# A change to a kernel

A Trainium2 kernel in raw Bass. Each change is traced through the code before it is run; then its result is given, and at the end why.

## The inputs

From the reference program:

~~~python
kernel_name = 'mk_recurrent_d1_jaxref_r8_241f96'
_drawn_inputs = setup_inputs
def setup_inputs(seed: int=0):
    np.random.seed(seed)
    _w = jnp.asarray
    def _L0_attn_setup():
        import jax, jax.numpy as jnp
        import numpy as np
        H = 512
        D = H // 4
        key = jax.random.key(seed)
        k1, k2, k3, k4, k5 = jax.random.split(key, 5)
        x = jax.random.normal(k1, (4, 512, H), dtype=jnp.float32)
        s_in = 1.0 / np.sqrt(H)
        Wqkv = jax.random.normal(k2, (H, 3 * D), dtype=jnp.float32) * s_in
        bqkv = jax.random.normal(k3, (3 * D,), dtype=jnp.float32) * 0.01
        Wo = jax.random.normal(k4, (D, H), dtype=jnp.float32) * (1.0 / np.sqrt(D))
        bo = jax.random.normal(k5, (H,), dtype=jnp.float32) * 0.01
        return {'x': x, 'Wqkv': Wqkv, 'bqkv': bqkv, 'Wo': Wo, 'bo': bo}
    _L0_attn_in = _L0_attn_setup()
    def _L0_ffn_setup():
        import jax, jax.numpy as jnp
        import numpy as np
        H = 512
        I = 1792
        G = 128
        def dequant(q, s, g=G):
            O, In = q.shape
            return (q.reshape(O, In // g, g).astype(s.dtype) * s[:, :, None]).reshape(O, In)
        key = jax.random.key(seed)
        ks = jax.random.split(key, 7)
        x = jax.random.normal(ks[0], (2, 256, H), dtype=jnp.float32)
        def mk_qlinear(kq, ksc, out_d, in_d):
            q = jax.random.randint(kq, (out_d, in_d), -8, 8, dtype=jnp.int32)
            s = jax.random.uniform(ksc, (out_d, in_d // G), dtype=jnp.float32, minval=0.005, maxval=0.02)
            return (q, s)
        gate_q, gate_s = mk_qlinear(ks[1], ks[2], I, H)
        up_q, up_s = mk_qlinear(ks[3], ks[4], I, H)
        down_q, down_s = mk_qlinear(ks[5], ks[6], H, I)
        return {'x': x, 'gate_q': gate_q, 'gate_s': gate_s, 'up_q': up_q, 'up_s': up_s, 'down_q': down_q, 'down_s': down_s}
    _L0_ffn_in = _L0_ffn_setup()
    _d = {'L0_attn_x': _L0_attn_in['x'], 'L0_attn_Wqkv': _L0_attn_in['Wqkv'], 'L0_attn_bqkv': _L0_attn_in['bqkv'], 'L0_attn_Wo': _L0_attn_in['Wo'], 'L0_attn_bo': _L0_attn_in['bo'], 'L0_ffn_gate_q': _L0_ffn_in['gate_q'], 'L0_ffn_gate_s': _L0_ffn_in['gate_s'], 'L0_ffn_up_q': _L0_ffn_in['up_q'], 'L0_ffn_up_s': _L0_ffn_in['up_s'], 'L0_ffn_down_q': _L0_ffn_in['down_q'], 'L0_ffn_down_s': _L0_ffn_in['down_s']}
    _x0 = _d['L0_attn_x']
    _d['L0_attn_x'] = jax.random.normal(jax.random.fold_in(jax.random.key(seed), 1), (1, 2048, 512), dtype=_x0.dtype)
    del _x0
    return _d
def setup_inputs(seed=0):
    import zlib
    import numpy as np
    out = dict(_drawn_inputs(seed))
    spreads = {}
    factors = {'L0_attn_bo': 2.688}
    for name, (base, spread) in spreads.items():
        noise = np.random.default_rng([zlib.crc32(name.encode()), seed]).standard_normal(out[name].shape)
        drawn = base * np.exp(spread * noise) if base else spread * noise
        out[name] = jnp.asarray(drawn.astype(out[name].dtype))
    for name, factor in factors.items():
        out[name] = (out[name] * factor).astype(out[name].dtype)
    return out
~~~

## The kernel

This version passes the check below. Parts that the changes do not touch are left out, as marked.

~~~python
from contextlib import ExitStack
import concourse.bass as bass
from concourse import mybir
F32 = mybir.dt.float32
F16 = mybir.dt.float16
BF16 = mybir.dt.bfloat16
I32 = mybir.dt.int32
ALU = mybir.AluOpType
ACT = mybir.ActivationFunctionType
AX_X = mybir.AxisListType.X
AX_XY = mybir.AxisListType.XY
ABSMAX = bass.bass_isa.ReduceOp.absmax
P = 128
ROWS = 2048
HID = 512
D = HID // 4
INNER = 1792
LN_EPS = 1e-5
HT = HID // P
OT = INNER // P
RT = ROWS // P
CHUNK = 512
NC = ROWS // CHUNK
TPC = CHUNK // P
HALF = 1024
NH = ROWS // HALF
X_EXP = 11
X_SCALE = float(2 ** X_EXP)
PROB_EXP = 8
SHIFT_EXP = 22
# ... lines 31 to 33 left out
SCALE_BITS = float((127 + 14 + 127) << 23)
INVERSE_BITS = float((127 + 127) << 23)
FULL = [("g", 0), ("u", 0), ("y", 0), ("g", 1), ("u", 1), ("y", 1),
        ("g", 2), ("u", 2), ("y", 2), ("g", 3), ("u", 3), ("y", 3)]
OPEN = [x for x in FULL if x[0] != "y"]
ACT_DRAINS = [("g", 0), ("u", 0), ("y", 1), ("y", 2), ("y", 3)]
DVE_DRAINS = [x for x in FULL if x not in ACT_DRAINS]
RING = 4
STEPS = NH * OT
MAX_ITEMS = [2, 1, 1, 2, 1, 0, 1, 1, 1, 1, 1, 2, 1, 1, 0, 0]
SHIFT_AT = 13
INVERT_AT = 4
OUT_AT = 12
LAG = 3
def before(step, of, opening):
    if isinstance(step, int) and step <= 2:
        return opening * step
    return (step - 2) * of + 2 * opening
def slot_of(step, at):
    if isinstance(step, int) and step < 2:
        return (step * len(OPEN) + at + 2) % (RING - 1)
    return at % RING
def products_before(step):
    return before(step, len(FULL), len(OPEN))
def act_drains_before(step):
    return before(step, len(ACT_DRAINS), 2)
def dve_drains_before(step):
    return before(step, len(DVE_DRAINS), 6)
def build(nc, x, xT, wqkv, bqkv, wo, bo, gate_q, gate_s, up_q, up_s, down_q, down_s, outT):
    ctx = ExitStack()
    with ctx:
        def sb(name, shape, dt, scope=ctx):
            return scope.enter_context(nc.sbuf_tensor(name, shape, dt))
        def pb(name, shape, dt, scope=ctx):
            return scope.enter_context(nc.psum_tensor(name, shape, dt))
        def sem(name):
            return ctx.enter_context(nc.semaphore(name))
# ... lines 71 to 74 left out
        attnT = sb("attnT", [P, HT, ROWS], F32)
# ... lines 76 to 78 left out
        gate_dq = sb("gate_dq", [P, OT, HT], F32)
        up_dq = sb("up_dq", [P, OT, HT], F32)
# ... lines 81 to 100 left out
        ysum = sb("ysum", [P, HT, ROWS], F32)
# ... lines 102 to 144 left out
        g32 = sb("g32", [P, 2, HALF], F32, ffn)
        u32 = sb("u32", [P, 2, HALF], F32, ffn)
        silu32 = sb("silu32", [P, HALF], F32, ffn)
        h32 = sb("h32", [P, 2, HALF], F32, ffn)
        h16 = sb("h16", [P, 2, 2, HALF], F16, ffn)
        x_res = sb("x_res", [P, HT, HALF], F32, ffn)
# ... lines 151 to 162 left out
        ffn_ps = pb("ffn_ps", [P, RING, 2, CHUNK], F32)
        names = """weights_landed wo_landed scales_landed residual_landed int4_landed
# ... lines 165 to 169 left out
            exp32_done exp16_done p_lo_ready pv_product p_summed sum_hi_ready sum_split sum_spread
            sum_inverted o_copied o_scaled o32_ready o_hi_ready o_lo_ready attn_product attn_stored
            dve_small ysum_zeroed ffn_product act_drained dve_drained silu_done h_ready h_hi_ready
            h_lo_ready y_added final_silu final_scaled final_ready""".split()
        s = {n: sem(n) for n in names}
        x_landed = [sem(f"x_landed_{c}") for c in range(NC)]
        def first(n):
            return isinstance(n, int) and n == 0
        block = ctx.enter_context(nc.Block())
        @block.sync
        def _(sp):
            xv = x.rearrange("(t p) h -> p t h", p=P)
            for c in range(NC):
                if c == 1:
                    sp.wait_ge(s["weights_landed"], 16)
                    sp.wait_ge(s["wo_landed"], 16)
                if c:
                    sp.wait_ge(x_landed[c - 1], 16)
                sp.dma_start(x_rows[:, c * TPC:(c + 1) * TPC, :],
                             xv[:, c * TPC:(c + 1) * TPC, :]).then_inc(x_landed[c], 16)
            xTv = xT.rearrange("(j p) r -> p j r", p=P)
            outv = outT.rearrange("(j p) r -> p j r", p=P)
            sp.wait_ge(s["attn_stored"], NC * HT)
            for half in range(NH):
                rows = slice(half * HALF, (half + 1) * HALF)
                if half:
                    sp.wait_ge(s["out_stored"], 16 * half * HT)
                sp.dma_start(x_res[:], xTv[:, :, rows]).then_inc(s["residual_landed"], 16)
                for j in range(HT):
                    sp.wait_ge(s["final_ready"], half * HT + j + 1)
                    sp.dma_start(outv[:, j, rows], x_res[:, j, :]).then_inc(s["out_stored"], 16)
            sp.wait_ge(s["out_stored"], 16 * NH * HT)
        @block.gpsimd
        def _(pool):
            nc.gpsimd.memset(ident[:], 0.0).then_inc(s["identity_zeroed"], 1)
            nc.gpsimd.memset(ones16[:], 1.0)
            nc.gpsimd.memset(shift_up[:], float(2 ** SHIFT_EXP)).then_inc(s["consts_ready"], 1)
            pool.wait_ge(s["identity_zeroed"], 1)
            nc.gpsimd.affine_select(out=ident[:], in_=ident[:], compare_op=ALU.not_equal, fill=1.0,
                                    base=0, pattern=[[-1, P]], channel_multiplier=1
                                    ).then_inc(s["identity_ready"], 1)
            pool.wait_ge(s["absmax_ready"], 1)
            nc.gpsimd.partition_all_reduce(absmax_all[:], absmax[:], P, ABSMAX
                                           ).then_inc(s["absmax_spread"], 1)
            for t in range(1, RT):
                if t % TPC == 0 or t == 1:
                    pool.wait_ge(s["moments_ready"], t // TPC + 1)
                if t >= 2 * TPC:
                    pool.wait_ge(s["xn_transposed"], t - 2 * TPC + 1)
                nc.gpsimd.tensor_scalar(xn16[:, t % (2 * TPC), 0, :], x_rows[:, t, :],
                                        x_mul[:, t:t + 1], x_add[:, t:t + 1],
                                        ALU.mult, ALU.add).then_inc(s["xn_hi_ready"], 1)
                if t < 2 * TPC:
                    continue
                pool.wait_ge(s["xn_hi_ready"], t)
                nc.gpsimd.tensor_scalar(x_rows[:, t, :], x_rows[:, t, :],
                                        x_mul[:, t:t + 1], x_add[:, t:t + 1],
                                        ALU.mult, ALU.add).then_inc(s["xn32_ready"], 1)
            for dst, src in ((gate16, gate_q), (up16, up_q), (down16, down_q)):
                pool.dma_start(dst[:], src).then_inc(s["int4_landed"], 16)
            pool.wait_ge(s["xn_lo_ready"], RT)
            nc.gpsimd.memset(ysum[:], 0.0).then_inc(s["ysum_zeroed"], 1)
            def sum_probabilities(n):
                for k in range(1, RT):
                    pool.wait_ge(s["exp32_done"], n * RT + k + 1)
                    if k == 1:
                        if not first(n):
                            pool.wait_ge(s["sum_split"], n)
                        total = p32[:, 0, :]
                    else:
                        pool.wait_ge(s["p_summed"], n * (RT - 1) + k - 1)
                        total = p_sum[:]
                    nc.gpsimd.tensor_tensor(p_sum[:], total, p32[:, k % 4, :], ALU.add
                                            ).then_inc(s["p_summed"], 1)
            sum_probabilities(0)
            with pool.Fori(1, NC) as n:
                sum_probabilities(n)
            def add(t, j, rows, drained):
                pool.wait_ge(s["act_drained"], drained)
                if not (isinstance(t, int) and t == 2):
                    pool.wait_ge(s["y_added"], (t - 3) * 3 + j)
                nc.gpsimd.tensor_tensor(ysum[:, j, rows], ysum[:, j, rows], y_part[:, j - 1, :],
                                        ALU.add).then_inc(s["y_added"], 1)
            def ffn_step(t, parity, half):
                with_y = half is not None
                if with_y:
                    rows = slice(half * HALF, (half + 1) * HALF)
                    add(t, 1, rows, act_drains_before(t) + 3)
                pool.wait_ge(s["h_hi_ready"], t)
                nc.gpsimd.tensor_tensor(h16[:, parity, 1, :], h32[:, parity, :],
                                        h16[:, parity, 0, :], ALU.subtract).then_inc(s["h_lo_ready"], 1)
                if with_y:
                    add(t, 2, rows, act_drains_before(t) + 4)
                    add(t, 3, rows, act_drains_before(t) + 5)
            def final_add(half, j):
                rows = slice(half * HALF, (half + 1) * HALF)
                pool.wait_ge(s["final_scaled"], half * HT + j + 1)
                pool.wait_ge(s["residual_landed"], 16 * (half + 1))
                xr = x_res[:, j, :] if isinstance(j, int) else \
                    x_res[:, bass.ds(j, 1), :].rearrange("p a r -> p (a r)")
                ys = ysum[:, j, rows] if isinstance(j, int) else \
                    ysum[:, bass.ds(j, 1), rows].rearrange("p a r -> p (a r)")
                nc.gpsimd.tensor_tensor(xr, ys, xr, ALU.add).then_inc(s["final_ready"], 1)
            ffn_step(1, 0, None)
            ffn_step(2, 1, 0)
            ffn_step(3, 0, 0)
            with pool.Fori(2, OT // 2) as pair:
                ffn_step(pair * 2, 1, 0)
                ffn_step(pair * 2 + 1, 0, 0)
            ffn_step(OT, 1, 0)
            ffn_step(OT + 1, 0, 0)
            with pool.Fori(0, HT) as j:
                ffn_step(j * 2 + OT + 2, 1, 1)
                ffn_step(j * 2 + OT + 3, 0, 1)
                final_add(0, j)
            with pool.Fori(OT // 2 + 1 + HT, OT) as pair:
                ffn_step(pair * 2, 1, 1)
                ffn_step(pair * 2 + 1, 0, 1)
            rows = slice((NH - 1) * HALF, NH * HALF)
            add(STEPS, 2, rows, act_drains_before(STEPS) + 1)
            add(STEPS, 3, rows, act_drains_before(STEPS) + 2)
            final_add(NH - 1, 0)
            final_add(NH - 1, 1)
        @block.scalar
        def _(act):
            act.dma_start(wqkv32[:], wqkv.rearrange("(i p) f -> p i f", p=P)
# ... lines 296 to 323 left out
            def store_v(c):
# ... lines 325 to 327 left out
                nc.scalar.activation(v16[:, 0, bass.ds(c * TPC, TPC), :],
                                     qkv_ps[:, 2, :].rearrange("p (t d) -> p t d", d=D), ACT.Copy,
                                     scale=qkv_unscale[:, 0:1]).then_inc(s["qkv_hi_ready"], 1)
                nc.scalar.activation(qkv32[:, 2, :], qkv_ps[:, 2, :], ACT.Copy,
                                     scale=qkv_unscale[:, 0:1]).then_inc(s["qkv32_ready"], 1)
# ... lines 333 to 373 left out
            def copy_o(m):
                act.wait_ge(s["pv_product"], (m + 1) * RT)
                if not first(m):
                    act.wait_ge(s["o_scaled"], m)
                nc.scalar.activation(o_raw[:], o_ps[:], ACT.Copy).then_inc(s["o_copied"], 1)
            def add_v_bias(m):
                act.wait_ge(s["o_scaled"], m + 1)
                if not first(m):
                    act.wait_ge(s["o_lo_ready"], m)
                    act.wait_ge(s["attn_product"], m * HT)
                args = dict(bias=bqkv_sc[:, 2:3])
                nc.scalar.activation(o32[:], o_norm[:], ACT.Identity, **args).then_inc(s["o32_ready"], 1)
                nc.scalar.activation(o16[:, 0, :], o_norm[:], ACT.Identity, **args
                                     ).then_inc(s["o_hi_ready"], 1)
            def store_attention(m, j):
                act.wait_ge(s["attn_product"], m * HT + j + 1)
                nc.scalar.activation(attnT[:, j, bass.ds(m * CHUNK, CHUNK)], tail_ps[:], ACT.Identity,
                                     scale=attn_unscale[:, 0:1], bias=bo_col[:, j:j + 1]
                                     ).then_inc(s["attn_stored"], 1)
# ... lines 393 to 404 left out
            with act.Fori(1, NC) as n:
                attention(n, True)
            def drain(t, order, item, dst, scale):
                act.wait_ge(s["ffn_product"], products_before(t) + order.index(item) + 1)
                src = ffn_ps[:, slot_of(t, order.index(item)), :, :]
                nc.scalar.activation(dst.rearrange("p (a b) -> p a b", b=CHUNK), src, ACT.Copy,
                                     scale=scale).then_inc(s["act_drained"], 1)
            def start_sums(t, order, parity, tile):
                if not (isinstance(t, int) and t < 2):
                    act.wait_ge(s["h_ready"], t - 1)
                drain(t, order, ("g", 0), g32[:, parity, :], gate_dq[:, bass.ds(tile, 1), 0])
                drain(t, order, ("u", 0), u32[:, parity, :], up_dq[:, bass.ds(tile, 1), 0])
            def silu_of(t, parity):
                act.wait_ge(s["dve_drained"], dve_drains_before(t + 1) - 1)
                if not first(t):
                    act.wait_ge(s["h_ready"], t)
                nc.scalar.activation(silu32[:], g32[:, parity, :], ACT.Silu).then_inc(s["silu_done"], 1)
            def h_hi(t, parity):
                act.wait_ge(s["h_ready"], t + 1)
                if not (isinstance(t, int) and t < 2):
                    act.wait_ge(s["ffn_product"], products_before(t + 1))
                nc.scalar.activation(h16[:, parity, 0, :], h32[:, parity, :], ACT.Copy
                                     ).then_inc(s["h_hi_ready"], 1)
            def y_drain(t, order, tile, j):
                if not (isinstance(t, int) and t == 2):
                    act.wait_ge(s["y_added"], (t - 3) * 3 + j)
                drain(t, order, ("y", j), y_part[:, j - 1, :], down_dq[:, j, bass.ds(tile, 1)])
            def ffn_step(t, parity, tile, y_tile):
                start_sums(t, FULL, parity, tile)
                y_drain(t, FULL, y_tile, 1)
                h_hi(t - 1, 1 - parity)
                y_drain(t, FULL, y_tile, 2)
                silu_of(t, parity)
                y_drain(t, FULL, y_tile, 3)
            def final_silu(half, j):
                rows = slice(half * HALF, (half + 1) * HALF)
                nc.scalar.activation(ysum[:, bass.ds(j, 1), rows], ysum[:, bass.ds(j, 1), rows],
                                     ACT.Silu).then_inc(s["final_silu"], 1)
            copy_o(NC - 1)
            act.wait_ge(s["p_summed"], NC * (RT - 1))
            start_sums(0, OPEN, 0, 0)
            add_v_bias(NC - 1)
            silu_of(0, 0)
            start_sums(1, OPEN, 1, 1)
            for j in range(2):
                store_attention(NC - 1, j)
            h_hi(0, 0)
            for j in range(2, HT):
                store_attention(NC - 1, j)
            silu_of(1, 1)
            ffn_step(2, 0, 2, 0)
            ffn_step(3, 1, 3, 1)
# ... lines 457 to 459 left out
            ffn_step(OT, 0, 0, OT - 2)
            ffn_step(OT + 1, 1, 1, OT - 1)
            with act.Fori(0, HT) as j:
                act.wait_ge(s["y_added"], 3 * OT)
                act.wait_ge(s["dve_drained"], dve_drains_before(OT + 1) + 1)
                final_silu(0, j)
                ffn_step(j * 2 + OT + 2, 0, j * 2 + 2, j * 2)
                ffn_step(j * 2 + OT + 3, 1, j * 2 + 3, j * 2 + 1)
            with act.Fori(OT // 2 + 1 + HT, OT) as pair:
                ffn_step(pair * 2, 0, pair * 2 - OT, pair * 2 - OT - 2)
                ffn_step(pair * 2 + 1, 1, pair * 2 + 1 - OT, pair * 2 - OT - 1)
            h_hi(STEPS - 1, 1)
            for i, j in enumerate((2, 3)):
                act.wait_ge(s["y_added"], (STEPS - 3) * 3 + j)
                act.wait_ge(s["ffn_product"], products_before(STEPS) + i + 1)
                nc.scalar.activation(y_part[:, j - 1, :].rearrange("p (a b) -> p a b", b=CHUNK),
                                     ffn_ps[:, j, :, :], ACT.Copy, scale=down_dq[:, j, OT - 2:OT - 1]
                                     ).then_inc(s["act_drained"], 1)
            for j in range(HT):
                act.wait_ge(s["dve_drained"], dve_drains_before(STEPS) + 2 + j + 1)
                final_silu(NH - 1, j)
        @block.vector
        def _(dve):
            small = [0]
            def chain(op):
                small[0] += 1
                op.then_inc(s["dve_small"], 1)
                dve.wait_ge(s["dve_small"], small[0])
            def statistics(c):
                dve.wait_ge(x_landed[c], 16)
                for t in range(c * TPC, (c + 1) * TPC):
                    last = nc.vector.bn_stats(bn6[:, t, :], x_rows[:, t, :])
                last.then_inc(s["stats_ready"], 1)
# ... lines 493 to 543 left out
            def reduce_scores(n, item):
                dve.wait_ge(s["max_product"], n * RT + item + 1)
                nc.vector.reduce_max(max_parts[:, item % 4, item // 4:item // 4 + 1],
                                     max_ps[:, item % 2, :], AX_X).then_inc(s["max_reduced"], 1)
# ... lines 548 to 637 left out
            def p_lo(n, k):
                dve.wait_ge(s["exp16_done"], n * RT + k + 1)
                nc.vector.tensor_tensor(p16[:, k % 4, 1, :], p32[:, k % 4, :], p16[:, k % 4, 0, :],
                                        ALU.subtract).then_inc(s["p_lo_ready"], 1)
            def split_sum(m):
                dve.wait_ge(s["p_summed"], (m + 1) * (RT - 1))
                if not first(m):
                    dve.wait_ge(s["sum_spread"], m)
                nc.vector.tensor_copy(p_sum16[:, 0, :], p_sum[:]).then_inc(s["sum_hi_ready"], 1)
                dve.wait_ge(s["sum_hi_ready"], m + 1)
                nc.vector.tensor_tensor(p_sum16[:, 1, :], p_sum[:], p_sum16[:, 0, :], ALU.subtract
                                        ).then_inc(s["sum_split"], 1)
            def invert_sum(m, j):
                dve.wait_ge(s["sum_spread"], m + 1)
                part = slice(j * P, (j + 1) * P)
                nc.vector.reciprocal(inv_sum[:, part], tail_ps[:, part]).then_inc(s["sum_inverted"], 1)
            def scale_o(m):
                dve.wait_ge(s["o_copied"], m + 1)
                dve.wait_ge(s["sum_inverted"], (m + 1) * TPC)
                if not first(m):
                    dve.wait_ge(s["o_hi_ready"], m)
                nc.vector.tensor_tensor(o_norm[:], o_raw[:], inv_sum[:], ALU.mult
                                        ).then_inc(s["o_scaled"], 1)
            def split_o(m):
                dve.wait_ge(s["o_hi_ready"], m + 1)
                nc.vector.tensor_tensor(o16[:, 1, :], o32[:], o16[:, 0, :], ALU.subtract
                                        ).then_inc(s["o_lo_ready"], 1)
# ... lines 665 to 688 left out
            attention(NC - 1, True, False)
            def accumulate(t, order, item, dst, scale):
                dve.wait_ge(s["ffn_product"], products_before(t) + order.index(item) + 1)
                dst = dst.rearrange("p (a b) -> p a b", b=CHUNK)
                nc.vector.scalar_tensor_tensor(dst, ffn_ps[:, slot_of(t, order.index(item)), :, :], scale,
                                               dst, ALU.mult, ALU.add).then_inc(s["dve_drained"], 1)
            def make_h(t, parity):
                dve.wait_ge(s["silu_done"], t + 1)
                dve.wait_ge(s["dve_drained"], dve_drains_before(t + 1))
                if not (isinstance(t, int) and t < 2):
                    dve.wait_ge(s["h_lo_ready"], t - 1)
                nc.vector.tensor_tensor(h32[:, parity, :], silu32[:], u32[:, parity, :], ALU.mult
                                        ).then_inc(s["h_ready"], 1)
            def gate_up(t, order, parity, tile, g, done):
                if g == 1:
                    dve.wait_ge(s["act_drained"], act_drains_before(t) + 1)
                else:
                    dve.wait_ge(s["dve_drained"], done + 2 * g - 3)
                accumulate(t, order, ("g", g), g32[:, parity, :], gate_dq[:, bass.ds(tile, 1), g])
                if g == 1:
                    dve.wait_ge(s["act_drained"], act_drains_before(t) + 2)
                else:
                    dve.wait_ge(s["dve_drained"], done + 2 * g - 2)
                accumulate(t, order, ("u", g), u32[:, parity, :], up_dq[:, bass.ds(tile, 1), g])
            def ffn_step(t, parity, tile, y_tile, half):
                rows = slice(half * HALF, (half + 1) * HALF)
                if isinstance(t, int) and t == 2:
                    dve.wait_ge(s["ysum_zeroed"], 1)
                else:
                    dve.wait_ge(s["dve_drained"], dve_drains_before(t) - 6)
                accumulate(t, FULL, ("y", 0), ysum[:, 0, rows], down_dq[:, 0, bass.ds(y_tile, 1)])
                for g in range(1, HT):
                    gate_up(t, FULL, parity, tile, g, dve_drains_before(t) + 1)
                make_h(t, parity)
            def final_scale(half, j):
                rows = slice(half * HALF, (half + 1) * HALF)
                dve.wait_ge(s["final_silu"], half * HT + j + 1)
                ys = ysum[:, bass.ds(j, 1), rows]
                nc.vector.tensor_tensor(ys, ys, attnT[:, bass.ds(j, 1), rows], ALU.mult
                                        ).then_inc(s["final_scaled"], 1)
            split_sum(NC - 1)
            gate_up(0, OPEN, 0, 0, 1, 0)
            for j in range(TPC):
                invert_sum(NC - 1, j)
            scale_o(NC - 1)
            gate_up(0, OPEN, 0, 0, 2, 0)
            gate_up(0, OPEN, 0, 0, 3, 0)
            split_o(NC - 1)
            make_h(0, 0)
            for g in range(1, HT):
                gate_up(1, OPEN, 1, 1, g, dve_drains_before(1))
            make_h(1, 1)
            ffn_step(2, 0, 2, 0, 0)
            ffn_step(3, 1, 3, 1, 0)
            with dve.Fori(2, OT // 2) as pair:
                ffn_step(pair * 2, 0, pair * 2, pair * 2 - 2, 0)
                ffn_step(pair * 2 + 1, 1, pair * 2 + 1, pair * 2 - 1, 0)
            ffn_step(OT, 0, 0, OT - 2, 0)
            ffn_step(OT + 1, 1, 1, OT - 1, 0)
            with dve.Fori(0, HT) as j:
                ffn_step(j * 2 + OT + 2, 0, j * 2 + 2, j * 2, 1)
                final_scale(0, j)
                ffn_step(j * 2 + OT + 3, 1, j * 2 + 3, j * 2 + 1, 1)
            with dve.Fori(OT // 2 + 1 + HT, OT) as pair:
                ffn_step(pair * 2, 0, pair * 2 - OT, pair * 2 - OT - 2, 1)
                ffn_step(pair * 2 + 1, 1, pair * 2 + 1 - OT, pair * 2 - OT - 1, 1)
            rows = slice((NH - 1) * HALF, NH * HALF)
            def close(product, j, tile, sums):
                dve.wait_ge(s["ffn_product"], products_before(STEPS) + product + 1)
                dve.wait_ge(s[sums[0]], sums[1])
                dst = ysum[:, j, rows].rearrange("p (a b) -> p a b", b=CHUNK)
                nc.vector.scalar_tensor_tensor(dst, ffn_ps[:, j, :, :], down_dq[:, j, tile:tile + 1],
                                               dst, ALU.mult, ALU.add).then_inc(s["dve_drained"], 1)
            done = dve_drains_before(STEPS)
            close(2, 0, OT - 2, ("dve_drained", done - 6))
            close(3, 1, OT - 2, ("y_added", 3 * (STEPS - 3) + 1))
            dve.wait_ge(s["h_hi_ready"], STEPS)
            nc.vector.tensor_tensor(h16[:, 1, 1, :], h32[:, 1, :], h16[:, 1, 0, :], ALU.subtract
                                    ).then_inc(s["h_lo_ready"], 1)
            summed = 3 * (STEPS - 2)
            for j, sums in enumerate((("dve_drained", done + 1), ("dve_drained", done + 2),
                                      ("y_added", summed + 1), ("y_added", summed + 2))):
                close(4 + j, j, OT - 1, sums)
            for j in range(HT):
                final_scale(NH - 1, j)
            for j in (2, 3):
                dve.wait_ge(s["final_scaled"], (NH - 1) * HT + j + 1)
                dve.wait_ge(s["residual_landed"], 16 * NH)
                dve.wait_ge(s["final_ready"], (NH - 1) * HT + j)
                nc.vector.tensor_tensor(x_res[:, j, :], ysum[:, j, rows], x_res[:, j, :], ALU.add
                                        ).then_inc(s["final_ready"], 1)
        @block.tensor
        def _(pe):
            PAIRS = ((0, 0), (0, 1), (1, 0))
# ... lines 783 to 862 left out
            def weighted_values(n, k):
                if k == 0 and first(n):
                    pe.wait_ge(s["qkv_lo_ready"], 3 * NC)
                pe.wait_ge(s["p_lo_ready"], n * RT + k + 1)
                if k == 0 and not first(n):
                    pe.wait_ge(s["o_copied"], n)
                for i, (a, b) in enumerate(PAIRS):
                    last = nc.tensor.matmul(o_ps[:], v16[:, a, k, :], p16[:, k % 4, b, :],
                                            start=(k == 0 and i == 0), stop=(k == RT - 1 and i == 2))
                last.then_inc(s["pv_product"], 1)
            def spread_sum(m):
                pe.wait_ge(s["sum_split"], m + 1)
                if not first(m):
                    pe.wait_ge(s["attn_stored"], m * HT)
                for part in range(2):
                    last = nc.tensor.matmul(tail_ps[:], ones16[:], p_sum16[:, part, :],
                                            start=(part == 0), stop=(part == 1))
                last.then_inc(s["sum_spread"], 1)
            def attention_out(m, j):
                if j == 0:
                    pe.wait_ge(s["o_lo_ready"], m + 1)
                else:
                    pe.wait_ge(s["attn_stored"], m * HT + j)
                for i, (a, b) in enumerate(PAIRS):
                    last = nc.tensor.matmul(tail_ps[:], wo16[:, a, j * P:(j + 1) * P], o16[:, b, :],
                                            start=(i == 0), stop=(i == 2))
                last.then_inc(s["attn_product"], 1)
# ... lines 890 to 910 left out
            for k in range(RT - LAG, RT):
                weighted_values(NC - 1, k)
            def drained(t, order, at):
                item = order[at]
                if item in ACT_DRAINS:
                    own = [x for x in ACT_DRAINS if x in order].index(item)
                    pe.wait_ge(s["act_drained"], act_drains_before(t) + own + 1)
                else:
                    own = [x for x in order if x in DVE_DRAINS].index(item)
                    pe.wait_ge(s["dve_drained"], dve_drains_before(t) + own + 1)
            def gate_up_product(t, order, at, tile, rows):
                kind, g = order[at]
                w16 = gate16 if kind == "g" else up16
                for half in range(2):
                    r0 = rows + half * CHUNK
                    for part in range(2):
                        last = nc.tensor.matmul(ffn_ps[:, slot_of(t, at), half, :],
                                                w16[:, g, bass.ds(tile * P, P)],
                                                xnT[:, part, g, r0:r0 + CHUNK],
                                                start=(part == 0), stop=(part == 1))
                last.then_inc(s["ffn_product"], 1)
            def down_product(slot, j, tile, h_parity):
                for half in range(2):
                    for part in range(2):
                        last = nc.tensor.matmul(
                            ffn_ps[:, slot, half, :],
                            down16[:, bass.ds(tile, 1), j * P:(j + 1) * P].rearrange("p a b -> p (a b)"),
                            h16[:, h_parity, part, half * CHUNK:(half + 1) * CHUNK],
                            start=(part == 0), stop=(part == 1))
                last.then_inc(s["ffn_product"], 1)
            def opening_step(t, at):
                n = t * len(OPEN) + at - (RING - 1)
                if n >= 0:
                    drained(n // len(OPEN), OPEN, n % len(OPEN))
                gate_up_product(t, OPEN, at, t, 0)
            def ffn_step(t, parity, tile, y_tile, rows):
                for at in range(len(FULL)):
                    if at >= RING:
                        drained(t, FULL, at - RING)
                    elif isinstance(t, int) and t == 2:
                        if at < RING - 1:
                            drained(1, OPEN, len(OPEN) - (RING - 1) + at)
                        else:
                            pe.wait_ge(s["attn_stored"], NC * HT)
                    else:
                        drained(t - 1, FULL, len(FULL) + at - RING)
                    kind, j = FULL[at]
                    if kind != "y":
                        gate_up_product(t, FULL, at, tile, rows)
                        continue
                    if j == 0:
                        pe.wait_ge(s["h_lo_ready"], t - 1)
                    down_product(at % RING, j, y_tile, parity)
            pe.wait_ge(s["int4_landed"], 3 * 16)
# ... lines 965 to 969 left out
            spread_sum(NC - 1)
            for at in range(3, len(OPEN)):
                opening_step(0, at)
            opening_step(1, 0)
            opening_step(1, 1)
            for j in range(HT):
                attention_out(NC - 1, j)
                opening_step(1, 2 + j)
            opening_step(1, 6)
            opening_step(1, 7)
            ffn_step(2, 0, 2, 0, 0)
            ffn_step(3, 1, 3, 1, 0)
            with pe.Fori(2, OT // 2) as pair:
# ... lines 983 to 989 left out
            for j in (2, 3, 0, 1):
                if j == 2:
                    pe.wait_ge(s["h_lo_ready"], STEPS - 1)
                drained(STEPS - 1, FULL, len(FULL) + j - RING)
                down_product(j, j, OT - 2, 0)
            pe.wait_ge(s["h_lo_ready"], STEPS)
            for j in range(HT):
                if j < 2:
                    pe.wait_ge(s["dve_drained"], dve_drains_before(STEPS) + j + 1)
                else:
                    pe.wait_ge(s["act_drained"], act_drains_before(STEPS) + j - 1)
                down_product(j, j, OT - 1, 1)
def kernel(L0_attn_x, L0_attn_Wqkv, L0_attn_bqkv, L0_attn_Wo, L0_attn_bo, L0_ffn_gate_q,
# ... lines 1003 to 1006 left out
    def columns(a, width):
        a = np.asarray(a).reshape(-1, P, width)
        return a.transpose(1, 0, 2)
    def grouped(q):
        q = np.asarray(q)
        return q.T.reshape(-1, P, q.shape[0]).transpose(1, 0, 2)
# ... lines 1013 to 1023 left out
    args = [nc.dram_tensor(name, a.shape, mybir.dt.from_np(a.dtype), kind="ExternalInput").ap()
            for name, a in arrays.items()]
    out = nc.dram_tensor("outT", (HID, ROWS), F32, kind="ExternalOutput").ap()
# ... lines 1027 to 1030 left out
~~~

## The check

Each version is built for the chip and then run in the instruction-level simulator with its race detector on. The run must end, and the outputs must be finite and agree with the reference within bounds. A version can fail by a data race, a semaphore race, a deadlock, NaN or inf, wrong values, a read of memory that it has not written, or a refusal by the build. The simulator fills memory that was never written with NaN and refuses most reads of bytes that still belong to an earlier tile.

## Change 1, to the kernel above

~~~diff
--- before.py
+++ after.py
@@ -35,9 +35,9 @@
 INVERSE_BITS = float((127 + 127) << 23)
 FULL = [("g", 0), ("u", 0), ("y", 0), ("g", 1), ("u", 1), ("y", 1),
         ("g", 2), ("u", 2), ("y", 2), ("g", 3), ("u", 3), ("y", 3)]
-OPEN = [x for x in FULL if x[0] != "y"]
 ACT_DRAINS = [("g", 0), ("u", 0), ("y", 1), ("y", 2), ("y", 3)]
-DVE_DRAINS = [x for x in FULL if x not in ACT_DRAINS]
+OPEN = [("g", 0), ("u", 0), ("g", 1), ("g", 3), ("u", 1), ("u", 3), ("g", 2), ("u", 2)]
+OPEN_ACT_DRAINS = [("g", 0), ("u", 0), ("g", 3), ("u", 3)]
 RING = 4
 STEPS = NH * OT
 MAX_ITEMS = [2, 1, 1, 2, 1, 0, 1, 1, 1, 1, 1, 2, 1, 1, 0, 0]
@@ -56,9 +56,9 @@
 def products_before(step):
     return before(step, len(FULL), len(OPEN))
 def act_drains_before(step):
-    return before(step, len(ACT_DRAINS), 2)
+    return before(step, len(ACT_DRAINS), len(OPEN_ACT_DRAINS))
 def dve_drains_before(step):
-    return before(step, len(DVE_DRAINS), 6)
+    return before(step, len(FULL) - len(ACT_DRAINS), len(OPEN) - len(OPEN_ACT_DRAINS))
 def build(nc, x, xT, wqkv, bqkv, wo, bo, gate_q, gate_s, up_q, up_s, down_q, down_s, outT):
     ctx = ExitStack()
     with ctx:
@@ -170,9 +170,10 @@
             exp32_done exp16_done p_lo_ready pv_product p_summed sum_hi_ready sum_split sum_spread
             sum_inverted o_copied o_scaled o32_ready o_hi_ready o_lo_ready attn_product attn_stored
             dve_small ysum_zeroed ffn_product act_drained dve_drained silu_done h_ready h_hi_ready
-            h_lo_ready y_added final_silu final_scaled final_ready""".split()
+            h_lo_ready y_added final_silu final_scaled final_ready last_ready last_h_lo_ready opening_added""".split()
         s = {n: sem(n) for n in names}
         x_landed = [sem(f"x_landed_{c}") for c in range(NC)]
+        last_group = ysum[:, 0:2, (NH - 1) * HALF:]
         def first(n):
             return isinstance(n, int) and n == 0
         block = ctx.enter_context(nc.Block())
@@ -196,7 +197,10 @@
                     sp.wait_ge(s["out_stored"], 16 * half * HT)
                 sp.dma_start(x_res[:], xTv[:, :, rows]).then_inc(s["residual_landed"], 16)
                 for j in range(HT):
-                    sp.wait_ge(s["final_ready"], half * HT + j + 1)
+                    if half == NH - 1 and j == HT - 1:
+                        sp.wait_ge(s["last_ready"], 1)
+                    else:
+                        sp.wait_ge(s["final_ready"], half * HT + j + 1)
                     sp.dma_start(outv[:, j, rows], x_res[:, j, :]).then_inc(s["out_stored"], 16)
             sp.wait_ge(s["out_stored"], 16 * NH * HT)
         @block.gpsimd
@@ -263,14 +267,25 @@
                     add(t, 3, rows, act_drains_before(t) + 5)
             def final_add(half, j):
                 rows = slice(half * HALF, (half + 1) * HALF)
-                pool.wait_ge(s["final_scaled"], half * HT + j + 1)
+                pool.wait_ge(s["final_scaled"], (half * HT + j) * 2 + 2)
                 pool.wait_ge(s["residual_landed"], 16 * (half + 1))
                 xr = x_res[:, j, :] if isinstance(j, int) else \
                     x_res[:, bass.ds(j, 1), :].rearrange("p a r -> p (a r)")
                 ys = ysum[:, j, rows] if isinstance(j, int) else \
                     ysum[:, bass.ds(j, 1), rows].rearrange("p a r -> p (a r)")
                 nc.gpsimd.tensor_tensor(xr, ys, xr, ALU.add).then_inc(s["final_ready"], 1)
+            def add_last_group(t):
+                for i, dst in enumerate((g32, u32)):
+                    pool.wait_ge(s["act_drained"], act_drains_before(t) + 3 + i)
+                    pool.wait_ge(s["dve_drained"], dve_drains_before(t) + 3 + i)
+                    nc.gpsimd.tensor_tensor(dst[:, t % 2, :], dst[:, t % 2, :], last_group[:, i, :],
+                                            ALU.add).then_inc(s["opening_added"], 1)
+            add_last_group(0)
             ffn_step(1, 0, None)
+            add_last_group(1)
+            pool.wait_ge(s["opening_added"], 4)
+            nc.gpsimd.memset(last_group, 0.0).then_inc(s["ysum_zeroed"], 1)
+            pool.wait_ge(s["ysum_zeroed"], 2)
             ffn_step(2, 1, 0)
             ffn_step(3, 0, 0)
             with pool.Fori(2, OT // 2) as pair:
@@ -278,18 +293,20 @@
                 ffn_step(pair * 2 + 1, 0, 0)
             ffn_step(OT, 1, 0)
             ffn_step(OT + 1, 0, 0)
+            ffn_step(OT + 2, 1, 1)
+            ffn_step(OT + 3, 0, 1)
             with pool.Fori(0, HT) as j:
-                ffn_step(j * 2 + OT + 2, 1, 1)
-                ffn_step(j * 2 + OT + 3, 0, 1)
+                ffn_step(j * 2 + OT + 4, 1, 1)
+                ffn_step(j * 2 + OT + 5, 0, 1)
                 final_add(0, j)
-            with pool.Fori(OT // 2 + 1 + HT, OT) as pair:
+            with pool.Fori(OT // 2 + 2 + HT, OT) as pair:
                 ffn_step(pair * 2, 1, 1)
                 ffn_step(pair * 2 + 1, 0, 1)
             rows = slice((NH - 1) * HALF, NH * HALF)
             add(STEPS, 2, rows, act_drains_before(STEPS) + 1)
             add(STEPS, 3, rows, act_drains_before(STEPS) + 2)
-            final_add(NH - 1, 0)
-            final_add(NH - 1, 1)
+            for j in range(HT - 1):
+                final_add(NH - 1, j)
         @block.scalar
         def _(act):
             act.dma_start(wqkv32[:], wqkv.rearrange("(i p) f -> p i f", p=P)
@@ -415,7 +432,10 @@
                 drain(t, order, ("g", 0), g32[:, parity, :], gate_dq[:, bass.ds(tile, 1), 0])
                 drain(t, order, ("u", 0), u32[:, parity, :], up_dq[:, bass.ds(tile, 1), 0])
             def silu_of(t, parity):
-                act.wait_ge(s["dve_drained"], dve_drains_before(t + 1) - 1)
+                if isinstance(t, int) and t < 2:
+                    act.wait_ge(s["opening_added"], 2 * t + 1)
+                else:
+                    act.wait_ge(s["dve_drained"], dve_drains_before(t + 1) - 1)
                 if not first(t):
                     act.wait_ge(s["h_ready"], t)
                 nc.scalar.activation(silu32[:], g32[:, parity, :], ACT.Silu).then_inc(s["silu_done"], 1)
@@ -429,28 +449,44 @@
                 if not (isinstance(t, int) and t == 2):
                     act.wait_ge(s["y_added"], (t - 3) * 3 + j)
                 drain(t, order, ("y", j), y_part[:, j - 1, :], down_dq[:, j, bass.ds(tile, 1)])
-            def ffn_step(t, parity, tile, y_tile):
+            def final_silu(half, j):
+                rows = slice(half * HALF, (half + 1) * HALF)
+                nc.scalar.activation(ysum[:, bass.ds(j, 1), rows], ysum[:, bass.ds(j, 1), rows],
+                                     ACT.Silu).then_inc(s["final_silu"], 1)
+            def ffn_step(t, parity, tile, y_tile, final=None):
                 start_sums(t, FULL, parity, tile)
+                if final is not None:
+                    final_silu(0, final)
                 y_drain(t, FULL, y_tile, 1)
                 h_hi(t - 1, 1 - parity)
                 y_drain(t, FULL, y_tile, 2)
                 silu_of(t, parity)
                 y_drain(t, FULL, y_tile, 3)
-            def final_silu(half, j):
-                rows = slice(half * HALF, (half + 1) * HALF)
-                nc.scalar.activation(ysum[:, bass.ds(j, 1), rows], ysum[:, bass.ds(j, 1), rows],
-                                     ACT.Silu).then_inc(s["final_silu"], 1)
             copy_o(NC - 1)
             act.wait_ge(s["p_summed"], NC * (RT - 1))
+            act.wait_ge(s["ysum_zeroed"], 1)
+            def drain_last_group(t, i):
+                if t:
+                    act.wait_ge(s["opening_added"], 1 + i)
+                kind, dq = (("g", gate_dq), ("u", up_dq))[i]
+                act.wait_ge(s["ffn_product"], products_before(t) + OPEN.index((kind, HT - 1)) + 1)
+                nc.scalar.activation(last_group[:, i, :].rearrange("p (a b) -> p a b", b=CHUNK),
+                                     ffn_ps[:, slot_of(t, OPEN.index((kind, HT - 1))), :, :],
+                                     ACT.Copy, scale=dq[:, t, HT - 1:HT]
+                                     ).then_inc(s["act_drained"], 1)
             start_sums(0, OPEN, 0, 0)
+            drain_last_group(0, 0)
+            drain_last_group(0, 1)
+            start_sums(1, OPEN, 1, 1)
             add_v_bias(NC - 1)
             silu_of(0, 0)
-            start_sums(1, OPEN, 1, 1)
-            for j in range(2):
-                store_attention(NC - 1, j)
+            drain_last_group(1, 0)
+            store_attention(NC - 1, 0)
+            drain_last_group(1, 1)
+            store_attention(NC - 1, 1)
             h_hi(0, 0)
-            for j in range(2, HT):
-                store_attention(NC - 1, j)
+            store_attention(NC - 1, 2)
+            store_attention(NC - 1, 3)
             silu_of(1, 1)
             ffn_step(2, 0, 2, 0)
             ffn_step(3, 1, 3, 1)
@@ -460,11 +496,10 @@
             ffn_step(OT, 0, 0, OT - 2)
             ffn_step(OT + 1, 1, 1, OT - 1)
             with act.Fori(0, HT) as j:
+                ffn_step(j * 2 + OT + 2, 0, j * 2 + 2, j * 2)
                 act.wait_ge(s["y_added"], 3 * OT)
                 act.wait_ge(s["dve_drained"], dve_drains_before(OT + 1) + 1)
-                final_silu(0, j)
-                ffn_step(j * 2 + OT + 2, 0, j * 2 + 2, j * 2)
-                ffn_step(j * 2 + OT + 3, 1, j * 2 + 3, j * 2 + 1)
+                ffn_step(j * 2 + OT + 3, 1, j * 2 + 3, j * 2 + 1, final=j)
             with act.Fori(OT // 2 + 1 + HT, OT) as pair:
                 ffn_step(pair * 2, 0, pair * 2 - OT, pair * 2 - OT - 2)
                 ffn_step(pair * 2 + 1, 1, pair * 2 + 1 - OT, pair * 2 - OT - 1)
@@ -694,7 +729,10 @@
                                                dst, ALU.mult, ALU.add).then_inc(s["dve_drained"], 1)
             def make_h(t, parity):
                 dve.wait_ge(s["silu_done"], t + 1)
-                dve.wait_ge(s["dve_drained"], dve_drains_before(t + 1))
+                if isinstance(t, int) and t < 2:
+                    dve.wait_ge(s["opening_added"], 2 * t + 2)
+                else:
+                    dve.wait_ge(s["dve_drained"], dve_drains_before(t + 1))
                 if not (isinstance(t, int) and t < 2):
                     dve.wait_ge(s["h_lo_ready"], t - 1)
                 nc.vector.tensor_tensor(h32[:, parity, :], silu32[:], u32[:, parity, :], ALU.mult
@@ -710,7 +748,14 @@
                 else:
                     dve.wait_ge(s["dve_drained"], done + 2 * g - 2)
                 accumulate(t, order, ("u", g), u32[:, parity, :], up_dq[:, bass.ds(tile, 1), g])
-            def ffn_step(t, parity, tile, y_tile, half):
+            def final_scale(half, j, parts=(0, 1)):
+                dve.wait_ge(s["final_silu"], half * HT + j + 1)
+                for part in parts:
+                    rows = slice(half * HALF + part * CHUNK, half * HALF + (part + 1) * CHUNK)
+                    ys = ysum[:, bass.ds(j, 1), rows]
+                    nc.vector.tensor_tensor(ys, ys, attnT[:, bass.ds(j, 1), rows], ALU.mult
+                                            ).then_inc(s["final_scaled"], 1)
+            def ffn_step(t, parity, tile, y_tile, half, final=None):
                 rows = slice(half * HALF, (half + 1) * HALF)
                 if isinstance(t, int) and t == 2:
                     dve.wait_ge(s["ysum_zeroed"], 1)
@@ -719,24 +764,21 @@
                 accumulate(t, FULL, ("y", 0), ysum[:, 0, rows], down_dq[:, 0, bass.ds(y_tile, 1)])
                 for g in range(1, HT):
                     gate_up(t, FULL, parity, tile, g, dve_drains_before(t) + 1)
+                if final is not None:
+                    final_scale(0, final[0], (final[1],))
                 make_h(t, parity)
-            def final_scale(half, j):
-                rows = slice(half * HALF, (half + 1) * HALF)
-                dve.wait_ge(s["final_silu"], half * HT + j + 1)
-                ys = ysum[:, bass.ds(j, 1), rows]
-                nc.vector.tensor_tensor(ys, ys, attnT[:, bass.ds(j, 1), rows], ALU.mult
-                                        ).then_inc(s["final_scaled"], 1)
             split_sum(NC - 1)
             gate_up(0, OPEN, 0, 0, 1, 0)
-            for j in range(TPC):
-                invert_sum(NC - 1, j)
+            invert_sum(NC - 1, 0)
+            invert_sum(NC - 1, 1)
+            gate_up(0, OPEN, 0, 0, 2, 0)
+            invert_sum(NC - 1, 2)
+            invert_sum(NC - 1, 3)
             scale_o(NC - 1)
-            gate_up(0, OPEN, 0, 0, 2, 0)
-            gate_up(0, OPEN, 0, 0, 3, 0)
+            gate_up(1, OPEN, 1, 1, 1, dve_drains_before(1))
             split_o(NC - 1)
             make_h(0, 0)
-            for g in range(1, HT):
-                gate_up(1, OPEN, 1, 1, g, dve_drains_before(1))
+            gate_up(1, OPEN, 1, 1, 2, dve_drains_before(1))
             make_h(1, 1)
             ffn_step(2, 0, 2, 0, 0)
             ffn_step(3, 1, 3, 1, 0)
@@ -745,11 +787,12 @@
                 ffn_step(pair * 2 + 1, 1, pair * 2 + 1, pair * 2 - 1, 0)
             ffn_step(OT, 0, 0, OT - 2, 0)
             ffn_step(OT + 1, 1, 1, OT - 1, 0)
+            ffn_step(OT + 2, 0, 2, 0, 1)
+            ffn_step(OT + 3, 1, 3, 1, 1)
             with dve.Fori(0, HT) as j:
-                ffn_step(j * 2 + OT + 2, 0, j * 2 + 2, j * 2, 1)
-                final_scale(0, j)
-                ffn_step(j * 2 + OT + 3, 1, j * 2 + 3, j * 2 + 1, 1)
-            with dve.Fori(OT // 2 + 1 + HT, OT) as pair:
+                ffn_step(j * 2 + OT + 4, 0, j * 2 + 4, j * 2 + 2, 1, final=(j, 0))
+                ffn_step(j * 2 + OT + 5, 1, j * 2 + 5, j * 2 + 3, 1, final=(j, 1))
+            with dve.Fori(OT // 2 + 2 + HT, OT) as pair:
                 ffn_step(pair * 2, 0, pair * 2 - OT, pair * 2 - OT - 2, 1)
                 ffn_step(pair * 2 + 1, 1, pair * 2 + 1 - OT, pair * 2 - OT - 1, 1)
             rows = slice((NH - 1) * HALF, NH * HALF)
@@ -760,23 +803,24 @@
                 nc.vector.scalar_tensor_tensor(dst, ffn_ps[:, j, :, :], down_dq[:, j, tile:tile + 1],
                                                dst, ALU.mult, ALU.add).then_inc(s["dve_drained"], 1)
             done = dve_drains_before(STEPS)
+            dve.wait_ge(s["h_hi_ready"], STEPS)
+            nc.vector.tensor_tensor(h16[:, 1, 1, :], h32[:, 1, :], h16[:, 1, 0, :], ALU.subtract
+                                    ).then_inc(s["last_h_lo_ready"], 1)
             close(2, 0, OT - 2, ("dve_drained", done - 6))
             close(3, 1, OT - 2, ("y_added", 3 * (STEPS - 3) + 1))
-            dve.wait_ge(s["h_hi_ready"], STEPS)
-            nc.vector.tensor_tensor(h16[:, 1, 1, :], h32[:, 1, :], h16[:, 1, 0, :], ALU.subtract
-                                    ).then_inc(s["h_lo_ready"], 1)
             summed = 3 * (STEPS - 2)
-            for j, sums in enumerate((("dve_drained", done + 1), ("dve_drained", done + 2),
-                                      ("y_added", summed + 1), ("y_added", summed + 2))):
-                close(4 + j, j, OT - 1, sums)
-            for j in range(HT):
-                final_scale(NH - 1, j)
-            for j in (2, 3):
-                dve.wait_ge(s["final_scaled"], (NH - 1) * HT + j + 1)
-                dve.wait_ge(s["residual_landed"], 16 * NH)
-                dve.wait_ge(s["final_ready"], (NH - 1) * HT + j)
-                nc.vector.tensor_tensor(x_res[:, j, :], ysum[:, j, rows], x_res[:, j, :], ALU.add
-                                        ).then_inc(s["final_ready"], 1)
+            close(4, 0, OT - 1, ("dve_drained", done + 1))
+            close(5, 1, OT - 1, ("dve_drained", done + 2))
+            final_scale(NH - 1, 0)
+            close(6, 2, OT - 1, ("y_added", summed + 1))
+            final_scale(NH - 1, 1)
+            close(7, 3, OT - 1, ("y_added", summed + 2))
+            final_scale(NH - 1, 2)
+            final_scale(NH - 1, 3)
+            dve.wait_ge(s["final_scaled"], NH * HT * 2)
+            dve.wait_ge(s["residual_landed"], 16 * NH)
+            nc.vector.tensor_tensor(x_res[:, HT - 1, :], ysum[:, HT - 1, rows], x_res[:, HT - 1, :],
+                                    ALU.add).then_inc(s["last_ready"], 1)
         @block.tensor
         def _(pe):
             PAIRS = ((0, 0), (0, 1), (1, 0))
@@ -911,12 +955,11 @@
             for k in range(RT - LAG, RT):
                 weighted_values(NC - 1, k)
             def drained(t, order, at):
-                item = order[at]
-                if item in ACT_DRAINS:
-                    own = [x for x in ACT_DRAINS if x in order].index(item)
-                    pe.wait_ge(s["act_drained"], act_drains_before(t) + own + 1)
+                item, by_act = order[at], ACT_DRAINS if order is FULL else OPEN_ACT_DRAINS
+                if item in by_act:
+                    pe.wait_ge(s["act_drained"], act_drains_before(t) + by_act.index(item) + 1)
                 else:
-                    own = [x for x in order if x in DVE_DRAINS].index(item)
+                    own = [x for x in order if x not in by_act].index(item)
                     pe.wait_ge(s["dve_drained"], dve_drains_before(t) + own + 1)
             def gate_up_product(t, order, at, tile, rows):
                 kind, g = order[at]
@@ -970,13 +1013,12 @@
             spread_sum(NC - 1)
             for at in range(3, len(OPEN)):
                 opening_step(0, at)
-            opening_step(1, 0)
-            opening_step(1, 1)
+            for at in range(5):
+                opening_step(1, at)
             for j in range(HT):
                 attention_out(NC - 1, j)
-                opening_step(1, 2 + j)
-            opening_step(1, 6)
-            opening_step(1, 7)
+                if j + 5 < len(OPEN):
+                    opening_step(1, 5 + j)
             ffn_step(2, 0, 2, 0, 0)
             ffn_step(3, 1, 3, 1, 0)
             with pe.Fori(2, OT // 2) as pair:
@@ -992,7 +1034,7 @@
                     pe.wait_ge(s["h_lo_ready"], STEPS - 1)
                 drained(STEPS - 1, FULL, len(FULL) + j - RING)
                 down_product(j, j, OT - 2, 0)
-            pe.wait_ge(s["h_lo_ready"], STEPS)
+            pe.wait_ge(s["last_h_lo_ready"], 1)
             for j in range(HT):
                 if j < 2:
                     pe.wait_ge(s["dve_drained"], dve_drains_before(STEPS) + j + 1)
~~~

### Trace

1. Hunks in order.
 - `OPEN` becomes g0,u0,g1,g3,u1,u3,g2,u2, and `OPEN_ACT_DRAINS` is added. The opening counts become 4 for ACT and 4 for DVE.
 - New semaphores `last_ready`, `last_h_lo_ready`, `opening_added`; new view `last_group` = ysum[:,0:2,1024:].
 - SP: the last store waits on `last_ready`.
 - Pool: `final_add` count doubled, `add_last_group`, a re-zero, steps 16 and 17 peeled off, three final adds.
 - ACT: `silu_of` waits on `opening_added`, `drain_last_group` added, `start_sums(1)` moved earlier, `final_silu` moved inside odd steps.
 - DVE: `make_h` waits, half-width `final_scale`, new opening order, peeled steps, new tail order.
 - PE: `drained`, opening order, wait on `last_h_lo_ready`.

2. Opening counts. ACT issues g0,u0 of step 0 (1,2), g3,u3 (3,4), g0,u0 of step 1 (5,6), then g3,u3 (7,8). `act_drains_before` gives 0,4,8. DVE issues g1,u1,g2,u2 twice: 1..4 and 5..8. `by_act.index(item)` and the `not in by_act` list follow the same orders, and each semaphore has one incrementing engine. From step 2 on the increments are 5 and 7 per step; 12-5=7 agrees with y0 plus six accumulations. In `gate_up` g=2 at t=1 waits on done+1=5 and done+2=6, which are g1 and u1 of step 1. Correct.

3. Ring slots. Step 0 at=0 uses slot 2, at=3 slot 2 again; `n = t*8+at-3` names the previous user. Step 0 at=6 (g2) waits for at=3 (g3), act_drained 3. Step 1 at=5,6,7 use slots (8+at+2)%3 = 0,1,2. Step 2 at=0,1,2 wait for exactly those: act 8, dve 7, dve 8, with `len(OPEN) - (RING - 1) + at`. So no product lands on an undrained slot, and no two engines meet in a bank. Slot 3 still waits for `attn_stored` at NC*HT. Where o_ps and tail_ps lie is left out.

4. Could the opening deadlock? Call step 0 products P0..P7 and step 1 Q0..Q7.
 - PE: spread_sum, P3..P7, Q0..Q4, A0, Q5, A1, Q6, A2, Q7, A3.
 - ACT drains P0,P1,P3,P5,Q0,Q1, then add_v_bias, silu 0, Q3, store 0, Q5, store 1, h_hi 0, stores 2 and 3, silu 1.
 - DVE: P2,P4, inverts 0-1, P6,P7, inverts 2-3, scale_o, Q2,Q4, split_o, make_h 0, Q6,Q7, make_h 1.
 P5 needs P2 drained (dve 1), Q0 needs P5 (act 4), Q1 needs P6 (dve 3), Q2 needs P7 (dve 4), Q3 needs Q0 (act 5), Q4 needs Q1 (act 6). All of these precede add_v_bias on ACT, which needs only scale_o; DVE reaches scale_o before Q2. Then split_o releases A0. Q5 needs Q2 (dve 5), done. A1 needs store 0, which follows Q3's drain. Q6 needs act 7, the same drain. A2 needs store 1, which follows Q5's drain, and Q5 is issued before A1. Q7 needs dve 6, done. The chain closes.

5. Pool's part in it. `add_last_group(0)` waits act 3/dve 3, then act 4/dve 4; all come before add_v_bias. silu 0 needs `opening_added` 1, and make_h 0 needs 2. `ffn_step(1, 0, None)` needs h_hi_ready 1, issued after store 1, which never waits for more than `opening_added` 2. `add_last_group(1)` needs act 7,8 and dve 7,8; Q6 and Q7 come after make_h 0. silu 1 needs 3, make_h 1 needs 4. No cycle.

6. Does g32 have ordered writers? ACT writes g0, DVE adds g1 after act+1, then g2 after its own g1, and Pool adds after dve+3, which is g2. Pool adds u32 after dve+4, u2. silu reads g32 after `opening_added` 2t+1; make_h reads u32 after 2t+2. Step 2 overwrites parity 0: `start_sums` waits h_ready 1, which follows silu 0, make_h 0 and both Pool adds. Closed by that wait.

7. last_group bytes. Pool's whole-ysum memset comes first, and ACT waits `ysum_zeroed` 1. The step 1 drain of part i waits `opening_added` 1+i, after Pool read part i. The re-zero follows `opening_added` 4, and the last ACT write is behind act 8. Might DVE's `ysum_zeroed` wait of 1 at t=2 be too weak? It touches ysum[:,0,0:1024], disjoint from last_group. DVE first touches half 1 at t=16. By then make_h(4) has waited h_lo_ready 3, which Pool raises after its own wait for `ysum_zeroed` 2. Ordered. The stale opening sums therefore never enter the second half.

8. Operands: Pool's add and memset are SBUF only. ACT reads [P,2,512] of PSUM and writes fp32 SBUF of the same shape, with a [P,1] fp32 scale as `drain` does. `dq[:, t, HT-1:HT]` picks tile t, group 3, matching product g3/u3. The g sums still hold groups 0,1,2 and 3 once each.

9. First-half finish. y_added 42 is reached after Pool step 15, and dve_before(15)+1 is y0 of step 15. ACT step 16 now precedes these waits but needs at most y_added 42 itself, and the finals start at t=17. Silus run at t=17,19,21,23. DVE scales at 18+2j and 19+2j, giving final_scaled 2j+1 and 2j+2. Pool's final_add(0,j) follows its step 19+2j and wants 2j+2. That scale waits on DVE's drains of step 19+2j. Pool's preceding add of y3 already required silu(19+2j), hence dve_before(20+2j)-1. PE needs nothing from Pool beyond h_lo already raised. The last trip j=3 uses t=24,25; the remaining loop is pair 13: t=26,27, tiles 12,13, y tiles 10,11. DVE peeled t=16,17 use tiles 2,3 and y tiles 0,1. Pool makes 27 h_lo increments over t=1..27, which satisfies PE's STEPS-1.

10. Tail. DVE waits h_hi_ready 28; ACT's h_hi(27) needs h_ready 28 and all step 27 products, whose DVE drains are done, so moving this before the closes adds no cycle. PE then reads h16[:,1,1] behind `last_h_lo_ready`. Its second products also wait for closes 2,3 and ACT drains. close(4), close(5) give done+3 and done+4, matching `final_silu` j=0,1. close(6) wants y_added 79, which is add(28,2) on top of 78; close(7) wants 80. final_scale 0 sits between close(5) and close(6) and needs ACT's silu 5, which needs only done+3. Silu 2,3 need done+5, done+6, both issued before their scales.

11. Output counts: half 1 final_add wants final_scaled 10,12,14; DVE's last add wants 16. Pool yields final_ready 5,6,7, and SP takes the fourth group on `last_ready` 1. x_res[:,3,:] is written after residual_landed 32, itself behind all first-half stores.

12. Moved ACT access: `start_sums(1)` now writes g32[:,1] and u32[:,1] before add_v_bias. g32 is in the `ffn` scope, and whether it shares bytes with o_raw, inv_sum or o_norm is in the omitted allocations. Printed lines do show that, by Q0, spread_sum and split_sum are past: PE completes matmuls in program order, as the Trainium skill's TensorE page states, and P5 needed DVE's drain after split_sum. g32[:,0] and u32[:,0], on both sides of g32[:,1], were already written this early. No printed line shows a clash.

13. Weighing: no certain fault is found, and every count agrees. The riskiest new access is the borrowed last_group in ysum, closed by `pool.wait_ge(s["ysum_zeroed"], 2)` together with the h_lo_ready chain. The leftover risk is the hidden overlap in step 12, a possible data race. The forecast is a pass.

Verdict before the run: it passes the check (chance of passing: 83 in 100).

### Result

The version passed the check.

## Why change 1 passed

A near version failed with a semaphore race:

~~~text
SemaphoreRace: DVE (I-2893) increments semaphore 165:h_lo_ready from 27 to 28 and is not ordered after PE (I-5067)'s wait for it >= 27, which can be met by Pool (I-560) (incremented it to 27) and also by this update: on hardware the wait may pass after either.
~~~

From that version to this one:

~~~diff
--- before.py
+++ after.py
@@ -171,5 +171,5 @@
             sum_inverted o_copied o_scaled o32_ready o_hi_ready o_lo_ready attn_product attn_stored
             dve_small ysum_zeroed ffn_product act_drained dve_drained silu_done h_ready h_hi_ready
-            h_lo_ready y_added final_silu final_scaled final_ready last_ready opening_added""".split()
+            h_lo_ready y_added final_silu final_scaled final_ready last_ready last_h_lo_ready opening_added""".split()
         s = {n: sem(n) for n in names}
         x_landed = [sem(f"x_landed_{c}") for c in range(NC)]
@@ -298,6 +298,6 @@
             with pool.Fori(0, HT) as j:
                 ffn_step(j * 2 + OT + 4, 1, 1)
+                ffn_step(j * 2 + OT + 5, 0, 1)
                 final_add(0, j)
-                ffn_step(j * 2 + OT + 5, 0, 1)
             with pool.Fori(OT // 2 + 2 + HT, OT) as pair:
                 ffn_step(pair * 2, 1, 1)
@@ -806,5 +806,5 @@
             dve.wait_ge(s["h_hi_ready"], STEPS)
             nc.vector.tensor_tensor(h16[:, 1, 1, :], h32[:, 1, :], h16[:, 1, 0, :], ALU.subtract
-                                    ).then_inc(s["h_lo_ready"], 1)
+                                    ).then_inc(s["last_h_lo_ready"], 1)
             close(2, 0, OT - 2, ("dve_drained", done - 6))
             close(3, 1, OT - 2, ("y_added", 3 * (STEPS - 3) + 1))
@@ -1035,5 +1035,5 @@
                 drained(STEPS - 1, FULL, len(FULL) + j - RING)
                 down_product(j, j, OT - 2, 0)
-            pe.wait_ge(s["h_lo_ready"], STEPS)
+            pe.wait_ge(s["last_h_lo_ready"], 1)
             for j in range(HT):
                 if j < 2:
~~~

The fragile place is the early last subtraction. Change 1 puts it before the closes, where it needs only `dve.wait_ge(s["h_hi_ready"], STEPS)`. In the earlier kernel it followed `close(3, 1, OT - 2, ...)`. That close waits for the fourth tail product, which PE issues after its wait `pe.wait_ge(s["h_lo_ready"], STEPS - 1)`, so DVE's increment came after that wait had passed.

The near version kept the early place but incremented `h_lo_ready`. The message names DVE's step from 27 to 28 and PE's wait for 27, which Pool's increment or DVE's can meet. The printed waits allow this: `make_h` of step 27 needs only `h_lo_ready` 26, and PE's step 27 products need only 26. Pool's 27th increment could therefore be missing when DVE's arrives, and PE would read the low half of h 26 too early (chip effect not run).

Here DVE increments `last_h_lo_ready` and PE waits on it with `pe.wait_ge(s["last_h_lo_ready"], 1)`. Only Pool increments `h_lo_ready`, 27 times. The diff between the two versions also moves Pool's `final_add(0, j)` behind the second step of its trip; that changes neither the count of 27 nor which engines increment the semaphore, so it is not what removes the race. The rule, from the check and the message, is that an increment which a wait does not count, but which could also meet it in place of one that it counts, must be ordered after that wait or after the increments that the wait counts.

The trace in hindsight. The forecast was right. Steps 9 and 10 hold the deciding facts: 27 increments by Pool, and PE's last wait on `last_h_lo_ready`. Step 10 tested the early subtraction only for a cycle and never asked who else could satisfy the wait for 27; step 13 ranked `last_group` as the main risk. One detail is false. Step 10 says silu 5 "needs only done+3", but on ACT's in-order queue it also follows the waits for `y_added` 77 and 78 and for the first two tail products; no cycle results. The counts for the opening, the ring and the outputs recompute correctly. Step 12 rested on left-out allocations; the pass reports no clash there in the simulator.

To carry over. When a semaphore's last increment comes from a different engine than the others and a change moves it to an earlier point, check that for every lower wait on that semaphore either the wait is already past or the increments that it counts have already come; a count that adds up does not show this, whereas a separate semaphore removes the question.
